# Per-sequence split of the activation load and transposes, with a reordered first up-projection, in a hand-synchronised LoRA expert FFN kernel

A Trainium2 kernel in raw Bass, reviewed for correctness before it was run.

## The reference

~~~python
import numpy as np
import jax
import jax.numpy as jnp
def _softmax(x, axis=-1):
    return jax.nn.softmax(x, axis=axis)
def _gelu(x):
    return jax.nn.gelu(x, approximate=True)
def _silu(x):
    return jax.nn.silu(x)
def _sigmoid(x):
    return jax.nn.sigmoid(x)
def _layernorm(x, axis=-1, eps=1e-05):
    m = jnp.mean(x, axis=axis, keepdims=True)
    v = jnp.var(x, axis=axis, keepdims=True)
    return (x - m) / jnp.sqrt(v + eps)
def _scatter_add(tgt, idx, src, axis=0):
    return tgt.at[idx].add(src)
def _segment_sum(src, seg, n):
    return jax.ops.segment_sum(src, seg, n)
kernel_name = 'mk_cond_resid_d1_seqx_r4_6250b3'
def setup_inputs(seed: int=0):
    np.random.seed(seed)
    _w = jnp.asarray
    def _rec_inputs():
        import jax
        import jax.numpy as jnp
        _rk = jax.random.key(seed)
        x = -0.0003929 + 0.9999 * jax.random.normal(jax.random.fold_in(_rk, 1), (8, 256, 256), jnp.float32)
        _lenS = 256 - jax.random.randint(jax.random.fold_in(_rk, 7), (8,), 0, max(1, 256 // 4) + 1, jnp.int32)
        _lenS2 = 256 - jax.random.randint(jax.random.fold_in(_rk, 8), (8,), 0, max(1, 256 // 4) + 1, jnp.int32)
        itok_B_0_7 = jax.random.randint(jax.random.fold_in(_rk, 11), (8,), 0, 8, jnp.int32)
        return (x, itok_B_0_7)
    x, itok_B_0_7 = _rec_inputs()
    def _L0_cond_setup():
        import jax, jax.numpy as jnp
        import numpy as np
        B, S, D, F = (32, 128, 256, 1024)
        R_COMMON, R_DOMAIN, E = (16, 16, 8)
        ALPHA = 2.0
        def _expert_lora(x, expert_ids, Wa, Wb):
            Ab = Wa[expert_ids]
            Bb = Wb[expert_ids]
            low = jnp.einsum('bsd,brd->bsr', x, Ab)
            return ALPHA * jnp.einsum('bsr,bor->bso', low, Bb)
        key = jax.random.key(seed)
        ks = jax.random.split(key, 12)
        sd = lambda k, shape: jax.random.normal(k, shape, dtype=jnp.float32) * (1.0 / np.sqrt(shape[-1]))
        return {'hidden_states': jax.random.normal(ks[0], (B, S, D), dtype=jnp.float32), 'expert_ids': jax.random.randint(ks[1], (B,), 0, E, dtype=jnp.int32), 'wi': sd(ks[2], (F, D)), 'wo': sd(ks[3], (D, F)), 'common_wi_a': sd(ks[4], (R_COMMON, D)), 'common_wi_b': sd(ks[5], (F, R_COMMON)), 'common_wo_a': sd(ks[6], (R_COMMON, F)), 'common_wo_b': sd(ks[7], (D, R_COMMON)), 'experts_wi_a': sd(ks[8], (E, R_DOMAIN, D)), 'experts_wi_b': sd(ks[9], (F, R_DOMAIN)) * jnp.ones((E, 1, 1)) * 0.0 + sd(ks[9], (E, F, R_DOMAIN)), 'experts_wo_a': sd(ks[10], (E, R_DOMAIN, F)), 'experts_wo_b': sd(ks[11], (E, D, R_DOMAIN))}
    _L0_cond_all = _L0_cond_setup()
    _L0_cond_in = {k: v for k, v in _L0_cond_all.items() if k in ('wi', 'wo', 'common_wi_a', 'common_wi_b', 'common_wo_a', 'common_wo_b', 'experts_wi_a', 'experts_wi_b', 'experts_wo_a', 'experts_wo_b')}
    del _L0_cond_all
    return {'x': x, 'itok_B_0_7': itok_B_0_7, 'L0_cond_wi': _L0_cond_in['wi'], 'L0_cond_wo': _L0_cond_in['wo'], 'L0_cond_common_wi_a': _L0_cond_in['common_wi_a'], 'L0_cond_common_wi_b': _L0_cond_in['common_wi_b'], 'L0_cond_common_wo_a': _L0_cond_in['common_wo_a'], 'L0_cond_common_wo_b': _L0_cond_in['common_wo_b'], 'L0_cond_experts_wi_a': _L0_cond_in['experts_wi_a'], 'L0_cond_experts_wi_b': _L0_cond_in['experts_wi_b'], 'L0_cond_experts_wo_a': _L0_cond_in['experts_wo_a'], 'L0_cond_experts_wo_b': _L0_cond_in['experts_wo_b']}
def reference(x, itok_B_0_7, L0_cond_wi, L0_cond_wo, L0_cond_common_wi_a, L0_cond_common_wi_b, L0_cond_common_wo_a, L0_cond_common_wo_b, L0_cond_experts_wi_a, L0_cond_experts_wi_b, L0_cond_experts_wo_a, L0_cond_experts_wo_b):
    import jax
    import jax.numpy as jnp
    def _L0_cond_ref(hidden_states, expert_ids, wi, wo, common_wi_a, common_wi_b, common_wo_a, common_wo_b, experts_wi_a, experts_wi_b, experts_wo_a, experts_wo_b):
        import jax, jax.numpy as jnp
        import numpy as np
        B, S, D, F = (32, 128, 256, 1024)
        R_COMMON, R_DOMAIN, E = (16, 16, 8)
        ALPHA = 2.0
        def _expert_lora(x, expert_ids, Wa, Wb):
            Ab = Wa[expert_ids]
            Bb = Wb[expert_ids]
            low = jnp.einsum('bsd,brd->bsr', x, Ab)
            return ALPHA * jnp.einsum('bsr,bor->bso', low, Bb)
        x = hidden_states
        hidden_i = jnp.einsum('bsd,fd->bsf', x, wi)
        hidden_i += ALPHA * jnp.einsum('bsr,fr->bsf', jnp.einsum('bsd,rd->bsr', x, common_wi_a), common_wi_b)
        hidden_i += _expert_lora(x, expert_ids, experts_wi_a, experts_wi_b)
        hidden_i = jax.nn.relu(hidden_i)
        hidden_o = jnp.einsum('bsf,df->bsd', hidden_i, wo)
        hidden_o += ALPHA * jnp.einsum('bsr,dr->bsd', jnp.einsum('bsf,rf->bsr', hidden_i, common_wo_a), common_wo_b)
        hidden_o += _expert_lora(hidden_i, expert_ids, experts_wo_a, experts_wo_b)
        return hidden_o
    x = x + _L0_cond_ref(x, itok_B_0_7, L0_cond_wi, L0_cond_wo, L0_cond_common_wi_a, L0_cond_common_wi_b, L0_cond_common_wo_a, L0_cond_common_wo_b, L0_cond_experts_wi_a, L0_cond_experts_wi_b, L0_cond_experts_wo_a, L0_cond_experts_wo_b)
    return x
_drawn_inputs = setup_inputs
def setup_inputs(seed=0):
    import zlib
    import numpy as np
    out = dict(_drawn_inputs(seed))
    spreads = {}
    factors = {}
    for name, (base, spread) in spreads.items():
        noise = np.random.default_rng([zlib.crc32(name.encode()), seed]).standard_normal(out[name].shape)
        drawn = base * np.exp(spread * noise) if base else spread * noise
        out[name] = jnp.asarray(drawn.astype(out[name].dtype))
    for name, factor in factors.items():
        out[name] = (out[name] * factor).astype(out[name].dtype)
    return out
~~~

## The kernel before

This version passed the check below.

~~~python
from contextlib import ExitStack
import concourse.bass as bass
from concourse import mybir
F32 = mybir.dt.float32
F32R = mybir.dt.float32r
I32 = mybir.dt.int32
ALU = mybir.AluOpType
ACT = mybir.ActivationFunctionType
HI, LO = 0, 1
ALPHA = 2.0
def conditional_ffn(nc, x, ids, wi, wo, c_wi_a, c_wi_b, c_wo_a, c_wo_b, e_wi_a, e_wi_b, e_wo_a, e_wo_b, out):
    P = 128
    B, S, D = x.shape
    F = wi.shape[0]
    E, R, _ = e_wi_a.shape
    KD = D // P
    MF = F // P
    PAIR = 2
    T = PAIR * S
    TT = T // P
    SEQ_TILES = TT // PAIR
    STEPS = B // PAIR
    ER = E * R
    BLK = 2 * R
    KL = 3 * R
    WIN = D + R
    WC = R + D + R
    BANK = 512
    FIRST_HALF, SECOND_HALF = range(MF // 2), range(MF // 2, MF)
    WARM_UP = 14
    PB = BANK // P
    WI_LOAD = [0, 1, 2, 2]
    assert ER == P and T == BANK and STEPS * PAIR == B and 4 * BLK == P and 2 * R == 32
    B_PART, B_LO, LOW_LO = [HI, LO, HI, HI], BLK, 2 * BLK
    BO_PART, BO_LO, TL_LO = [LO, HI, HI], 0, 2 * R
    WIN_AT = [0, R]
    OUT_AT = [R, 0]
    RANK_AT = [0, D]
    xv = x.rearrange("(q b) (p u) d -> q p b (u d)", b=PAIR, p=P)
    ov = out.rearrange("(q b) (p u) d -> q b u p d", b=PAIR, p=P)
    bi_parts = nc.dram_tensor("bi_parts", [2, ER, F], F32, kind="Internal").ap()
    bo_parts = nc.dram_tensor("bo_parts", [2, ER, D], F32, kind="Internal").ap()
    with ExitStack() as ctx:
        def sb(name, shape, dt=F32):
            return ctx.enter_context(nc.sbuf_tensor(name, shape, dt))
        def sem(name):
            return ctx.enter_context(nc.semaphore(name))
        bank_h = [ctx.enter_context(nc.psum_tensor(f"bank_h{i}", [P, BANK], F32)) for i in range(4)]
        bank_o = [ctx.enter_context(nc.psum_tensor(f"bank_o{i}", [P, BANK], F32)) for i in range(2)]
        bank_x = [ctx.enter_context(nc.psum_tensor(f"bank_x{i}", [P, BANK], F32)) for i in range(2)]
        out_bank = [bank_h[0], bank_h[1], bank_o[0], bank_o[1]]
        tl_bank = [bank_h[2], bank_h[3], bank_h[2], bank_h[3]]
        ident = sb("ident", [P, P])
        warm = sb("warm", [P, 2])
        idt = sb("idt", [1, B], I32)
        wi_nat = sb("wi_nat", [P, MF, D])
        wo_nat = sb("wo_nat", [P, KD, F])
        ai_nat = sb("ai_nat", [ER, D])
        aic_nat = sb("aic_nat", [R, D])
        ao_nat = sb("ao_nat", [ER, F])
        aoc_nat = sb("aoc_nat", [KL, F])
        bi_raw = sb("bi_raw", [P, E, MF * R])
        bi_nat = sb("bi_nat", [P, MF, ER])
        bic_nat = sb("bic_nat", [P, MF, R])
        bo_raw = sb("bo_raw", [P, E, KD * R])
        bo_nat = sb("bo_nat", [P, KD, ER])
        boc_nat = sb("boc_nat", [P, KD, R])
        bi0_raw = sb("bi0_raw", [P, PAIR, MF, R])
        bi0_nat = sb("bi0_nat", [P, PAIR, MF, P])
        bo0_raw = sb("bo0_raw", [P, PAIR, KD, R])
        bo0_nat = sb("bo0_nat", [P, PAIR, KD, KL])
        boc0_nat = sb("boc0_nat", [P, KD, KL])
        wiT = [sb(f"wiT{s}", [P, KD, F], F32R) for s in (HI, LO)]
        aiT = [sb(f"aiT{s}", [P, KD * ER + KD * R], F32R) for s in (HI, LO)]
        aoT = [sb(f"aoT{s}", [P, MF, ER], F32R) for s in (HI, LO)]
        biT = [sb(f"biT{s}", [ER, F], F32R) for s in (HI, LO)]
        boT = [sb(f"boT{s}", [ER, D], F32R) for s in (HI, LO)]
        aoc_stack = sb("aoc_stack", [KL, F], F32R)
        boc_stack = sb("boc_stack", [KL, D], F32R)
        wcat = [sb(f"wcat{s}", [P, MF, WC], F32R) for s in (HI, LO)]
        ai_stack = sb("ai_stack", [P, PAIR, KD, P], F32R)
        bi_stack = sb("bi_stack", [P, PAIR, F], F32R)
        bo_stack = sb("bo_stack", [KL, PAIR, D], F32R)
        x_nat = sb("x_nat", [P, TT, D])
        x_res = sb("x_res", [P, TT, D])
        xT = [sb(f"xT{s}", [P, KD, T], F32R) for s in (HI, LO)]
        low_stack = sb("low_stack", [P, T], F32R)
        hid = [sb(f"hid{s}", [P, MF, T], F32R) for s in (HI, LO)]
        lo_sb = [sb(f"lo_sb{i}", [P, P // R, R]) for i in range(2)]
        lo_stack = [sb(f"lo_stack{i}", [KL, P], F32R) for i in range(2)]
        o_sb = sb("o_sb", [P, TT, D])
        ids_in, x_in = sem("ids_in"), sem("x_in")
        wi_in = [sem(f"wi_in{i}") for i in range(3)]
        wo_in, ai_in, ao_in, bi_in, bo_in = (sem(n) for n in ("wo_in", "ai_in", "ao_in", "bi_in", "bo_in"))
        bi0_in = [sem(f"bi0_in{b}") for b in range(PAIR)]
        bo0_in, bic_in, boc_in, aoc_in = (sem(n) for n in ("bo0_in", "bic_in", "boc_in", "aoc_in"))
        ident_zero, ident_ready = sem("ident_zero"), sem("ident_ready")
        nat_ready, bi0_common = sem("nat_ready"), sem("bi0_common")
        bi0_expert = sem("bi0_expert")
        warm_ready = sem("warm_ready")
        wt_done, wt_hi, wt_out = sem("wt_done"), sem("wt_hi"), sem("wt_out")
        aoc_hi, aoc_lo = sem("aoc_hi"), sem("aoc_lo")
        common_ready = sem("common_ready")
        parts_out = sem("parts_out")
        ai_ready, ao_ready = sem("ai_ready"), [sem(f"ao_ready{b}") for b in range(PAIR)]
        bi_loaded, bo_loaded = sem("bi_loaded"), [sem(f"bo_loaded{b}") for b in range(PAIR)]
        res_ready = sem("res_ready")
        xt_done, xt_hi, xt_lo = sem("xt_done"), sem("xt_hi"), sem("xt_lo")
        low_done, low_hi, low_lo = sem("low_done"), sem("low_hi"), sem("low_lo")
        up_done, hid_hi, hid_lo = sem("up_done"), sem("hid_hi"), sem("hid_lo")
        main_done, lo_copied = sem("main_done"), sem("lo_copied")
        tl_done, tl_hi, tl_lo = sem("tl_done"), sem("tl_hi"), sem("tl_lo")
        fin_done, added, stored = sem("fin_done"), sem("added"), sem("stored")
        FIRST = ["wi0", "ai", "wi1", ("main", 0), ("main", 1), "bi000", "bi001", ("low",), ("main", 2),
                 "bi010", "bi011", "wi2", ("main", 3), ("lora", 0), ("lora", 1), "bo0", "boc", "wi3", ("main", 4),
                 ("lora", 2), ("lora", 3), "wo0", ("main", 5), ("lora", 4), "wo1", "ao0", ("main", 6),
                 ("lora", 5), "ao1", "wo2", "wo3", ("main", 7), ("lora", 6), "bo", ("lora", 7), "bi0", "bi1"]
        ORDER = [what for what in FIRST if isinstance(what, str)]
        OUT = {name: n + 1 for n, name in enumerate(ORDER)}
        def group(name, bank, wait, tiles=(), products=(), hi=(), lo=()):
            return dict(name=name, bank=bank, wait=wait, tiles=tiles, products=products, hi=hi, lo=lo)
        def scatter(ap, n, at=0):
            def view(t):
                return t.rearrange("n (p j) -> n j p", j=n)[:, at:at + PB, :]
            return view(ap)
        def g_wi(i, bank):
            tiles = [(bank[:, (k * 2 + jj) * P:(k * 2 + jj + 1) * P], wi_nat[:, 2 * i + jj, k * P:(k + 1) * P])
                     for k in range(KD) for jj in range(2)]
            to = [wiT[s][:, :, 2 * i * P:2 * (i + 1) * P] for s in (HI, LO)]
            src = bank[:, :].rearrange("p (k f) -> p k f", k=KD)
            return group(f"wi{i}", bank, [(wi_in[WI_LOAD[i]], 16)], tiles, hi=[(to[HI], src, None)],
                         lo=[(to[LO], src, to[HI], None)])
        def g_ai(bank):
            n = KD * ER + KD * R
            tiles = [(bank[:, k * ER:(k + 1) * ER], ai_nat[:, k * P:(k + 1) * P]) for k in range(KD)]
            tiles += [(bank[:, KD * ER + k * R:KD * ER + (k + 1) * R], aic_nat[:, k * P:(k + 1) * P]) for k in range(KD)]
            return group("ai", bank, [(ai_in, 32)], tiles, hi=[(aiT[HI][:, :], bank[:, 0:n], None)],
                         lo=[(aiT[LO][:, :], bank[:, 0:n], aiT[HI][:, :], None)])
        def g_bi0(b, half, bank):
            tiles = [(bank[:, i * P:(i + 1) * P], bi0_nat[:, b, half * PB + i, :]) for i in range(PB)]
            def rows(ap, at, n):
                return scatter(ap[at:at + n, b, :], MF, half * PB)
            src = bank[:, :].rearrange("n (j p) -> n j p", p=P)
            return group(f"bi0{b}{half}", bank, [(bi0_expert, b + 1), (bi0_common, b + 1)], tiles, hi=[(rows(bi_stack, 0, P), src, None)],
                         lo=[(rows(bi_stack, B_LO, BLK), src[B_LO:B_LO + BLK], rows(bi_stack, B_LO, BLK), None)])
        def columns_pk(ap):
            return ap.rearrange("n (p k) -> n k p", k=KD)
        def g_bo0(bank):
            tiles = [(bank[0:KL, (b * KD + k) * P:(b * KD + k + 1) * P], bo0_nat[:, b, k, :])
                     for b in range(PAIR) for k in range(KD)]
            hi, lo = [], []
            for b in range(PAIR):
                src = bank[0:KL, b * KD * P:(b + 1) * KD * P].rearrange("n (k p) -> n k p", p=P)
                lo_rows = columns_pk(bo_stack[BO_LO:BO_LO + R, b, :])
                hi.append((columns_pk(bo_stack[:, b, :]), src, None))
                lo.append((lo_rows, src[BO_LO:BO_LO + R], lo_rows, None))
            return group("bo0", bank, [(nat_ready, 1)], tiles, hi=hi, lo=lo)
        def g_boc(bank):
            tiles = [(bank[0:KL, k * P:(k + 1) * P], boc0_nat[:, k, :]) for k in range(KD)]
            src = bank[0:KL, 0:KD * P].rearrange("n (k p) -> n k p", p=P)
            lo_rows = columns_pk(boc_stack[BO_LO:BO_LO + R, :])
            return group("boc", bank, [(nat_ready, 1)], tiles, hi=[(columns_pk(boc_stack[:, :]), src, ALPHA)],
                         lo=[(lo_rows, src[BO_LO:BO_LO + R], lo_rows, ALPHA)])
        def g_wo(i, bank):
            tiles = [(bank[:, (jj * KD + k) * P:(jj * KD + k + 1) * P], wo_nat[:, k, (2 * i + jj) * P:(2 * i + jj + 1) * P])
                     for jj in range(2) for k in range(KD)]
            to = [wcat[s][:, 2 * i:2 * i + 2, R:R + D] for s in (HI, LO)]
            src = bank[:, :].rearrange("p (j d) -> p j d", d=D)
            products = [(bank[:, jj * D:(jj + 1) * D], aoc_stack[:, (2 * i + jj) * P:(2 * i + jj + 1) * P], boc_stack[:, :])
                        for jj in range(2)]
            return group(f"wo{i}", bank, [(wo_in, 16), (aoc_lo, 1), (wt_out, OUT["boc"])], tiles, products,
                         hi=[(to[HI], src, None)], lo=[(to[LO], src, to[HI], None)])
        def g_ao(half, bank):
            tiles = [(bank[:, i * ER:(i + 1) * ER], ao_nat[:, (half * PB + i) * P:(half * PB + i + 1) * P]) for i in range(PB)]
            to = [aoT[s][:, half * PB:(half + 1) * PB, :] for s in (HI, LO)]
            src = bank[:, :].rearrange("p (j n) -> p j n", n=ER)
            return group(f"ao{half}", bank, [(ao_in, 16)], tiles, hi=[(to[HI], src, None)],
                         lo=[(to[LO], src, to[HI], None)])
        def g_bi(half, bank):
            tiles = [(bank[:, i * P:(i + 1) * P], bi_nat[:, half * PB + i, :]) for i in range(PB)]
            src = bank[:, :].rearrange("n (j p) -> n j p", p=P)
            to = [scatter(biT[s][:, :], MF, half * PB) for s in (HI, LO)]
            return group(f"bi{half}", bank, [(nat_ready, 2)], tiles, hi=[(to[HI], src, None)],
                         lo=[(to[LO], src, to[HI], None)])
        def g_bo(bank):
            tiles = [(bank[:, k * P:(k + 1) * P], bo_nat[:, k, :]) for k in range(KD)]
            src = bank[:, 0:KD * P].rearrange("n (k p) -> n k p", p=P)
            to = [columns_pk(boT[s][:, :]) for s in (HI, LO)]
            return group("bo", bank, [(nat_ready, 3)], tiles, hi=[(to[HI], src, None)],
                         lo=[(to[LO], src, to[HI], None)])
        o0, o1, x0, x1 = bank_o[0], bank_o[1], bank_x[0], bank_x[1]
        G = {g["name"]: g for g in (
            g_wi(0, o0), g_ai(bank_h[3]), g_wi(1, o1), g_bi0(0, 0, x1), g_bi0(0, 1, o0), g_bi0(1, 0, o1), g_bi0(1, 1, x1),
            g_wi(2, o0), g_bo0(o1), g_boc(x1), g_wi(3, x0), g_wo(0, o0), g_wo(1, o1), g_ao(0, x1), g_ao(1, x0),
            g_wo(2, o0), g_wo(3, o1), g_bo(x1), g_bi(0, x0), g_bi(1, o0))}
        before, last_in = {}, {}
        for name in ORDER:
            key = G[name]["bank"].name
            before[name] = last_in.get(key)
            last_in[key] = name
        def spread(copy, to, src, blocks, every=R, at=0):
            to = to.rearrange("p j (i c) -> p j i c", c=every)[:, :, :, at:at + R]
            return copy(to, src.unsqueeze(2).broadcast_to([P, src.shape[1], blocks, R]))
        def spread_ai(copy, b, at, src):
            hi, lo = (src(s).bitcast(F32) for s in (HI, LO))
            spread(copy, ai_stack[:, b, :, 0:3 * BLK], hi, 3, BLK, at)
            return copy(ai_stack[:, b, :, 3 * BLK + at:3 * BLK + at + R], lo)
        block = ctx.enter_context(nc.Block())
        @block.sync
        def _(sp):
            sp.dma_start(x_nat[:, :, :].rearrange("p (b u) d -> p b (u d)", b=PAIR), xv[0]).then_inc(x_in, 16)
            sp.dma_start(idt[:, :], ids.rearrange("(o n) -> o n", o=1)).then_inc(ids_in, 16)
            sp.dma_start(ai_nat[:, :], e_wi_a.rearrange("e r d -> (e r) d")).then_inc(ai_in, 16)
            sp.dma_start(aic_nat[:, :], c_wi_a).then_inc(ai_in, 16)
            sp.dma_start(bic_nat[:, :, :], c_wi_b.rearrange("(p j) r -> p j r", p=P)).then_inc(bic_in, 16)
            sp.wait_ge(ids_in, 16)
            first = [sp.value_load(idt[0:1, b:b + 1], min_val=0, max_val=E - 1) for b in range(PAIR)]
            for b in range(PAIR):
                sp.dma_start(bi0_raw[:, b, :, :], e_wi_b[bass.ds(first[b], 1), :, :].rearrange("o (p j) r -> (o p) j r", p=P)
                             ).then_inc(bi0_in[b], 16)
            for b in range(PAIR):
                sp.dma_start(bo0_raw[:, b, :, :], e_wo_b[bass.ds(first[b], 1), :, :].rearrange("o (p k) r -> (o p) k r", p=P)
                             ).then_inc(bo0_in, 16)
            sp.dma_start(boc_nat[:, :, :], c_wo_b.rearrange("(p k) r -> p k r", p=P)).then_inc(boc_in, 16)
            sp.dma_start(wi_nat[:, 4:, :], wi.rearrange("(j p) d -> p j d", p=P)[:, 4:, :]).then_inc(wi_in[2], 16)
            for i in range(3):
                sp.dma_start(aoc_nat[i * R:(i + 1) * R, :], c_wo_a).then_inc(aoc_in, 16)
            sp.dma_start(wo_nat[:, :, :], wo.rearrange("(k p) f -> p k f", p=P)).then_inc(wo_in, 16)
            sp.dma_start(ao_nat[:, :], e_wo_a.rearrange("e r f -> (e r) f")).then_inc(ao_in, 16)
            sp.dma_start(bi_raw[:, :, :], e_wi_b.rearrange("e (p j) r -> p e (j r)", p=P)).then_inc(bi_in, 16)
            sp.dma_start(bo_raw[:, :, :], e_wo_b.rearrange("e (p k) r -> p e (k r)", p=P)).then_inc(bo_in, 16)
            def expert_rows(step):
                rows = []
                for b in range(PAIR):
                    e = sp.value_load(idt[0:1, bass.ds(step * PAIR + b, 1)], min_val=0, max_val=E - 1)
                    rows.append(sp.snap(e * R))
                return rows
            def load_bi(rows):
                for b in range(PAIR):
                    for i, s in enumerate(B_PART):
                        sp.dma_start(bi_stack[i * BLK:i * BLK + R, b, :].bitcast(F32),
                                     bi_parts[s, bass.ds(rows[b], R), :]).then_inc(bi_loaded, 16)
            def load_bo(rows, b):
                for i, s in enumerate(BO_PART):
                    at = i * R
                    sp.dma_start(bo_stack[at:at + R, b, :].bitcast(F32),
                                 bo_parts[s, bass.ds(rows[b], R), :]).then_inc(bo_loaded[b], 16)
            def store(step, t):
                sp.wait_ge(added, step * TT + t + 1)
                at = step if isinstance(step, int) else bass.ds(step, 1)
                to = ov[at, t // SEQ_TILES, t % SEQ_TILES, :, :]
                sp.dma_start(to if isinstance(step, int) else to.rearrange("o p d -> (o p) d"),
                             o_sb[:, t, :]).then_inc(stored, 16)
            with sp.Fori(0, STEPS - 1) as q:
                rows = expert_rows(q + 1)
                sp.wait_ge(res_ready, q + 1)
                sp.wait_ge(xt_done, (q + 1) * KD)
                sp.dma_start(x_nat[:, :, :].rearrange("p (b u) d -> p b (u d)", b=PAIR),
                             xv[bass.ds(q + 1, 1), :, :, :].rearrange("o p b n -> (o p) b n")).then_inc(x_in, 16)
                sp.wait_ge(up_done, (q + 1) * MF)
                sp.wait_ge(parts_out, 64)
                load_bi(rows)
                store(q, 0)
                store(q, 1)
                sp.wait_ge(fin_done, q * TT + 2)
                load_bo(rows, 0)
                store(q, 2)
                store(q, 3)
                sp.wait_ge(fin_done, q * TT + 4)
                load_bo(rows, 1)
            for t in range(TT):
                store(STEPS - 1, t)
            sp.wait_ge(stored, STEPS * TT * 16)
        @block.gpsimd
        def _(pool):
            nc.gpsimd.memset(warm[:, :], 0.0).then_inc(warm_ready, 1)
            nc.gpsimd.memset(ident[:, :], 0.0).then_inc(ident_zero, 1)
            pool.wait_ge(ident_zero, 1)
            nc.gpsimd.affine_select(out=ident[:, :], in_=ident[:, :], compare_op=ALU.not_equal, fill=1.0, base=0,
                                    pattern=[[-1, P]], channel_multiplier=1).then_inc(ident_ready, 1)
            def experts(step):
                return [pool.value_load(idt[0:1, bass.ds(step * PAIR + b, 1)], min_val=0, max_val=E - 1)
                        for b in range(PAIR)]
            def copy_ai(at):
                for b in range(PAIR):
                    last = spread_ai(nc.gpsimd.tensor_copy, b, 0, lambda s: aiT[s][:, 0:KD * ER].rearrange("p (k n) -> p k n", k=KD)[
                        :, :, bass.ds(at[b], R)])
                last.then_inc(ai_ready, 1)
            def copy_ao(at, b):
                to = [0, R + D][b]
                for s in (HI, LO):
                    last = nc.gpsimd.tensor_copy(wcat[s][:, :, to:to + R], aoT[s][:, :, bass.ds(at[b], R)].bitcast(F32))
                last.then_inc(ao_ready[b], 1)
            pool.wait_ge(ids_in, 16)
            at = [pool.snap(e * R) for e in experts(0)]
            pool.wait_ge(wt_out, OUT["ai"])
            copy_ai(at)
            pool.wait_ge(bo0_in, 32)
            pool.wait_ge(boc_in, 16)
            for b in range(PAIR):
                spread(nc.gpsimd.tensor_copy, bo0_nat[:, b, :, :], bo0_raw[:, b, :, :], 3)
            spread(nc.gpsimd.tensor_copy, boc0_nat[:, :, :], boc_nat[:, :, :], 3).then_inc(nat_ready, 1)
            pool.wait_ge(aoc_in, 3 * 16)
            nc.gpsimd.tensor_copy(aoc_stack[:, :], aoc_nat[:, :]).then_inc(aoc_hi, 1)
            pool.wait_ge(aoc_hi, 1)
            rows = aoc_stack[TL_LO:KL, :]
            nc.gpsimd.tensor_tensor(rows, aoc_nat[TL_LO:KL, :], rows.bitcast(F32), ALU.subtract).then_inc(aoc_lo, 1)
            pool.wait_ge(aoc_lo, 1)
            pool.wait_ge(bi_in, 16)
            nc.gpsimd.tensor_copy(bi_nat[:, :, :].rearrange("p j (e r) -> p j e r", r=R),
                                  bi_raw[:, :, :].rearrange("p e (j r) -> p j e r", r=R)).then_inc(nat_ready, 1)
            pool.wait_ge(bo_in, 16)
            nc.gpsimd.tensor_copy(bo_nat[:, :, :].rearrange("p k (e r) -> p k e r", r=R),
                                  bo_raw[:, :, :].rearrange("p e (k r) -> p k e r", r=R)).then_inc(nat_ready, 1)
            pool.wait_ge(wt_out, OUT["ao1"])
            for b in range(PAIR):
                copy_ao(at, b)
            with pool.Fori(0, STEPS - 1) as q:
                at = [pool.snap(e * R) for e in experts(q + 1)]
                pool.wait_ge(low_done, q + 1)
                copy_ai(at)
                pool.wait_ge(main_done, q * TT + 2)
                copy_ao(at, 0)
                pool.wait_ge(main_done, q * TT + 4)
                copy_ao(at, 1)
        @block.scalar
        def _(act):
            for i in range(2):
                act.dma_start(wi_nat[:, 2 * i:2 * i + 2, :], wi.rearrange("(j p) d -> p j d", p=P)[:, 2 * i:2 * i + 2, :]
                              ).then_inc(wi_in[i], 16)
            act.wait_ge(warm_ready, 1)
            nc.scalar.copy(warm[:, 1:2], warm[:, 0:1])
            def group_hi(name):
                g = G[name]
                act.wait_ge(wt_done, OUT[name])
                for out_, src, scale in g["hi"]:
                    last = nc.scalar.copy(out_, src) if scale is None else nc.scalar.mul(out_, src, scale)
                last.then_inc(wt_hi, 1)
            def x_hi(step):
                for k in range(KD):
                    act.wait_ge(xt_done, step * KD + k + 1)
                    nc.scalar.copy(xT[HI][:, k, :], bank_x[k][:, :]).then_inc(xt_hi, 1)
            def lowi_hi(step):
                act.wait_ge(low_done, step + 1)
                nc.scalar.mul(low_stack[:, :], bank_x[0][:, :], ALPHA).then_inc(low_hi, 1)
            def hidden_hi(step, m):
                act.wait_ge(up_done, step * MF + m + 1)
                nc.scalar.activation(hid[HI][:, m, :], bank_h[m % 4][:, :], ACT.Relu).then_inc(hid_hi, 1)
            def low_copy(step, t):
                act.wait_ge(main_done, step * TT + t + 1)
                at = RANK_AT[t // SEQ_TILES]
                ranks = out_bank[t][:, at:at + R]
                nc.scalar.copy(lo_sb[t % 2][:, :, :], ranks.unsqueeze(1).broadcast_to([P, P // R, R])).then_inc(lo_copied, 1)
            def tl_part(step, t):
                act.wait_ge(tl_done, step * TT + t + 1)
                nc.scalar.mul(lo_stack[t % 2][:, :], tl_bank[t][0:KL, 0:P], ALPHA).then_inc(tl_hi, 1)
            def down(step, more):
                low_copy(step, 0)
                tl_part(step, 0)
                if more:
                    x_hi(step + 1)
                low_copy(step, 1)
                tl_part(step, 1)
                low_copy(step, 2)
                tl_part(step, 2)
                low_copy(step, 3)
                tl_part(step, 3)
                if more:
                    lowi_hi(step + 1)
            x_hi(0)
            for what in FIRST:
                if isinstance(what, str):
                    group_hi(what)
                    if what == "wi1":
                        for b in range(PAIR):
                            act.wait_ge(bi0_in[b], 16)
                            spread(nc.scalar.copy, bi0_nat[:, b, :, :], bi0_raw[:, b, :, :], 4, BLK).then_inc(bi0_expert, 1)
                        act.wait_ge(wt_out, OUT["ai"])
                        for b in range(PAIR):
                            last = spread_ai(nc.scalar.copy, b, R,
                                             lambda s: aiT[s][:, KD * ER:].rearrange("p (k n) -> p k n", k=KD))
                        last.then_inc(common_ready, 1)
                elif what[0] == "low":
                    lowi_hi(0)
                elif what[0] == "lora":
                    hidden_hi(0, what[1])
            act.wait_ge(wt_out, OUT["bo"])
            for s in (HI, LO):
                act.dma_start(bo_parts[s], boT[s][:, :].bitcast(F32)).then_inc(parts_out, 16)
            act.wait_ge(wt_out, OUT["bi1"])
            for s in (HI, LO):
                act.dma_start(bi_parts[s], biT[s][:, :].bitcast(F32)).then_inc(parts_out, 16)
            with act.Fori(0, STEPS - 1) as q:
                down(q, True)
                for m in range(MF):
                    hidden_hi(q + 1, m)
            down(STEPS - 1, False)
        @block.vector
        def _(dve):
            def lo_part(out_, src, scale, hi):
                op = ALU.max if scale is None else ALU.mult
                return nc.vector.scalar_tensor_tensor(out=out_, in0=src, scalar=0.0 if scale is None else scale,
                                                      in1=hi.bitcast(F32), op0=op, op1=ALU.subtract)
            def group_out(name):
                g = G[name]
                dve.wait_ge(wt_hi, OUT[name])
                for out_, src, hi, scale in g["lo"]:
                    last = (nc.vector.tensor_tensor(out_, src, hi.bitcast(F32), ALU.subtract) if scale is None
                            else lo_part(out_, src, scale, hi))
                last.then_inc(wt_out, 1)
            def x_lo(step):
                for k in range(KD):
                    dve.wait_ge(xt_hi, step * KD + k + 1)
                    nc.vector.tensor_tensor(xT[LO][:, k, :], bank_x[k][:, :], xT[HI][:, k, :].bitcast(F32),
                                            ALU.subtract).then_inc(xt_lo, 1)
            def keep_x(step):
                dve.wait_ge(x_in, (step + 1) * 16)
                if not isinstance(step, int):
                    dve.wait_ge(added, step * TT)
                nc.vector.tensor_copy(x_res[:, :, :], x_nat[:, :, :]).then_inc(res_ready, 1)
            def lowi_lo(step):
                dve.wait_ge(low_hi, step + 1)
                rows = low_stack[LOW_LO:LOW_LO + BLK, :]
                lo_part(rows, bank_x[0][LOW_LO:LOW_LO + BLK, :], ALPHA, rows).then_inc(low_lo, 1)
            def hidden_lo(step, m):
                dve.wait_ge(hid_hi, step * MF + m + 1)
                lo_part(hid[LO][:, m, :], bank_h[m % 4][:, :], None, hid[HI][:, m, :]).then_inc(hid_lo, 1)
            def tl_lo_part(step, t):
                dve.wait_ge(tl_hi, step * TT + t + 1)
                rows = lo_stack[t % 2][TL_LO:KL, :]
                lo_part(rows, tl_bank[t][TL_LO:KL, 0:P], ALPHA, rows).then_inc(tl_lo, 1)
            def add(step, t):
                b = t // SEQ_TILES
                dve.wait_ge(fin_done, step * TT + t + 1)
                if t == 0:
                    dve.wait_ge(res_ready, step + 1)
                    dve.wait_ge(stored, step * TT * 16)
                nc.vector.tensor_tensor(o_sb[:, t, :], out_bank[t][:, OUT_AT[b]:OUT_AT[b] + D], x_res[:, t, :],
                                        ALU.add).then_inc(added, 1)
            def down(step, more):
                tl_lo_part(step, 0)
                if more:
                    x_lo(step + 1)
                add(step, 0)
                tl_lo_part(step, 1)
                add(step, 1)
                tl_lo_part(step, 2)
                add(step, 2)
                tl_lo_part(step, 3)
                if more:
                    lowi_lo(step + 1)
                add(step, 3)
                if more:
                    keep_x(step + 1)
            x_lo(0)
            for what in FIRST:
                if isinstance(what, str):
                    group_out(what)
                    if what == "wi1":
                        dve.wait_ge(bic_in, 16)
                        for b in range(PAIR):
                            spread(nc.vector.tensor_copy, bi0_nat[:, b, :, :], bic_nat[:, :, :], 4, BLK, R).then_inc(bi0_common, 1)
                        keep_x(0)
                elif what[0] == "low":
                    lowi_lo(0)
                elif what[0] == "lora":
                    hidden_lo(0, what[1])
            with dve.Fori(0, STEPS - 1) as q:
                down(q, True)
                for m in range(MF):
                    hidden_lo(q + 1, m)
            down(STEPS - 1, False)
        @block.tensor
        def _(pe):
            def run_group(name):
                g = G[name]
                for s, v in g["wait"]:
                    pe.wait_ge(s, v)
                if before[name]:
                    pe.wait_ge(wt_out, OUT[before[name]])
                for i, (dst, src) in enumerate(g["tiles"]):
                    last = nc.tensor.matmul(dst, src, ident[0:src.shape[0], 0:src.shape[0]], is_transpose=True,
                                            start=(i == 0), stop=(not g["products"] and i == len(g["tiles"]) - 1))
                for i, (dst, lhsT, rhs) in enumerate(g["products"]):
                    last = nc.tensor.matmul(dst, lhsT, rhs, start=False, stop=(i == len(g["products"]) - 1))
                last.then_inc(wt_done, 1)
            def transpose_x(step):
                if not isinstance(step, int):
                    pe.wait_ge(wt_out, OUT[ORDER[-1]])
                pe.wait_ge(x_in, (step + 1) * 16)
                for k in range(KD):
                    for t in range(TT):
                        last = nc.tensor.transpose(bank_x[k][:, t * P:(t + 1) * P], x_nat[:, t, k * P:(k + 1) * P],
                                                   ident[:, :])
                    last.then_inc(xt_done, 1)
            def low_in(step, b):
                if b == 0:
                    pe.wait_ge(xt_lo, (step + 1) * KD)
                    pe.wait_ge(ai_ready, step + 1)
                cols = slice(b * S, (b + 1) * S)
                for k in range(KD):
                    for s in (HI, LO):
                        last = nc.tensor.matmul(bank_x[0][:, cols], ai_stack[:, b, k, :], xT[s][:, k, cols],
                                                start=(k == 0 and s == HI), stop=(k == KD - 1 and s == LO))
                if b == PAIR - 1:
                    last.then_inc(low_done, 1)
            def up_main(step, m):
                if m >= 4:
                    pe.wait_ge(hid_lo, step * MF + m - 3)
                f = slice(m * P, (m + 1) * P)
                for i, (sw, sx, k) in enumerate((sw, sx, k) for sw, sx in ((HI, HI), (HI, LO), (LO, HI))
                                                for k in range(KD)):
                    if isinstance(step, int) and m == 0:
                        if i == 0:
                            pe.wait_ge(wt_hi, OUT["wi0"])
                        if sx == LO:
                            pe.wait_ge(xt_lo, k + 1)
                        if sw == LO:
                            pe.wait_ge(wt_out, OUT["wi0"])
                    nc.tensor.matmul(bank_h[m % 4][:, :], wiT[sw][:, k, f], xT[sx][:, k, :], start=(i == 0), stop=False)
            def up_lora(step, m):
                if m == 0:
                    pe.wait_ge(low_lo, step + 1)
                    if isinstance(step, int):
                        pe.wait_ge(wt_out, OUT["bi011"])
                    else:
                        pe.wait_ge(bi_loaded, step * PAIR * 4 * 16)
                for b in range(PAIR):
                    cols = slice(b * S, (b + 1) * S)
                    last = nc.tensor.matmul(bank_h[m % 4][:, cols], bi_stack[:, b, m * P:(m + 1) * P],
                                            low_stack[:, cols], start=False, stop=(b == PAIR - 1))
                last.then_inc(up_done, 1)
            def up(step):
                for m in range(1, MF + 1):
                    if m < MF:
                        up_main(step, m)
                    up_lora(step, m - 1)
            def first_up():
                for what in FIRST:
                    if isinstance(what, str):
                        if what == "bi000":
                            pe.wait_ge(xt_lo, KD)
                        if what == "wi3":
                            pe.wait_ge(low_lo, 1)
                        run_group(what)
                    elif what[0] == "low":
                        pe.wait_ge(common_ready, 1)
                        low_in(0, 0)
                        low_in(0, 1)
                    elif what[0] == "lora":
                        up_lora(0, what[1])
                    else:
                        m = what[1]
                        if m in (2, 4, 6):
                            pe.wait_ge(wt_out, OUT[f"wi{m // 2}"])
                        if m == 3:
                            pe.wait_ge(wt_out, OUT["ai"])
                        up_main(0, m)
            def main(step, t, tiles=range(MF)):
                b = t // SEQ_TILES
                tok = slice(t * P, (t + 1) * P)
                win = slice(WIN_AT[b], WIN_AT[b] + WIN)
                if 0 in tiles:
                    if t % SEQ_TILES == 0:
                        pe.wait_ge(ao_ready[b], step + 1)
                    if t == 1:
                        pe.wait_ge(hid_lo, step * MF + 6)
                    if t == 2:
                        pe.wait_ge(wt_out, OUT[ORDER[-1]])
                        pe.wait_ge(added, step * TT)
                for m in tiles:
                    if t == 0:
                        pe.wait_ge(hid_lo, step * MF + max(m + 1, 5))
                    for i, (sh, sw) in enumerate(((HI, HI), (HI, LO), (LO, HI))):
                        last = nc.tensor.matmul(out_bank[t][:, 0:WIN], hid[sh][:, m, tok], wcat[sw][:, m, win],
                                                start=(m == 0 and i == 0), stop=(m == MF - 1 and i == 2))
                if MF - 1 in tiles:
                    last.then_inc(main_done, 1)
            def turn_low(step, t):
                pe.wait_ge(lo_copied, step * TT + t + 1)
                if t < 2:
                    pe.wait_ge(hid_lo, step * MF + 7 + t)
                nc.tensor.transpose(tl_bank[t][:, 0:P], lo_sb[t % 2][:, :, :].rearrange("p i r -> p (i r)"),
                                    ident[:, :]).then_inc(tl_done, 1)
            def fin(step, t):
                b = t // SEQ_TILES
                pe.wait_ge(tl_lo, step * TT + t + 1)
                if t % SEQ_TILES == 0:
                    pe.wait_ge(bo_loaded[b], step * 3 * 16)
                nc.tensor.matmul(out_bank[t][:, OUT_AT[b]:OUT_AT[b] + D], lo_stack[t % 2][:, :], bo_stack[:, b, :],
                                 start=False, stop=True, skip_group_check=True).then_inc(fin_done, 1)
            def down(step, more):
                main(step, 0)
                main(step, 1)
                turn_low(step, 0)
                if more:
                    transpose_x(step + 1)
                main(step, 2, FIRST_HALF)
                fin(step, 0)
                turn_low(step, 1)
                main(step, 2, SECOND_HALF)
                main(step, 3, FIRST_HALF)
                fin(step, 1)
                turn_low(step, 2)
                main(step, 3, SECOND_HALF)
                fin(step, 2)
                if more:
                    low_in(step + 1, 0)
                turn_low(step, 3)
                if more:
                    low_in(step + 1, 1)
                    up_main(step + 1, 0)
                fin(step, 3)
            pe.wait_ge(ident_ready, 1)
            for _ in range(WARM_UP):
                nc.tensor.transpose(bank_h[0][:, 0:P], ident[:, :], ident[:, :])
            transpose_x(0)
            first_up()
            pe.wait_ge(wt_out, OUT["wo3"])
            with pe.Fori(0, STEPS - 1) as q:
                down(q, True)
                up(q + 1)
            down(STEPS - 1, False)
_INS = ["x", "itok_B_0_7", "L0_cond_wi", "L0_cond_wo", "L0_cond_common_wi_a", "L0_cond_common_wi_b",
        "L0_cond_common_wo_a", "L0_cond_common_wo_b", "L0_cond_experts_wi_a", "L0_cond_experts_wi_b",
        "L0_cond_experts_wo_a", "L0_cond_experts_wo_b"]
def kernel(**inputs):
    import numpy as np
    import concourse.bacc as bacc
    from concourse.bass_utils import run_bass_kernel_spmd
    nc = bacc.Bacc("TRN2", target_bir_lowering=False, num_devices=1)
    arrays, args = {}, []
    for name in _INS:
        a = np.ascontiguousarray(inputs[name])
        arrays[f"in_{name}"] = a
        args.append(nc.dram_tensor(f"in_{name}", a.shape, mybir.dt.from_np(a.dtype), kind="ExternalInput").ap())
    args.append(nc.dram_tensor("out_0", inputs["x"].shape, F32, kind="ExternalOutput").ap())
    conditional_ffn(nc, *args)
    result = run_bass_kernel_spmd(nc, [arrays], core_ids=[0])
    return result.results[0]["out_0"]
~~~

## The change

The change shortens the start of the kernel. Each pair of sequences now arrives as two transfers with one semaphore each, and the second sequence of the first pair is issued from the scalar queue so that both halves travel early. The tensor engine transposes the first sequence, then the first weight group, then the second sequence. The first up-projection is pulled ahead of the second weight group, and its three high/low products are reordered so that the one needing the low part of x comes last. The warm-up is cut to ten transposes.

~~~diff
--- before.py
+++ after.py
@@ -26,18 +26,18 @@
     WIN = D + R
     WC = R + D + R
     BANK = 512
     FIRST_HALF, SECOND_HALF = range(MF // 2), range(MF // 2, MF)
-    WARM_UP = 14
+    WARM_UP = 10
     PB = BANK // P
     WI_LOAD = [0, 1, 2, 2]
     assert ER == P and T == BANK and STEPS * PAIR == B and 4 * BLK == P and 2 * R == 32
     B_PART, B_LO, LOW_LO = [HI, LO, HI, HI], BLK, 2 * BLK
     BO_PART, BO_LO, TL_LO = [LO, HI, HI], 0, 2 * R
     WIN_AT = [0, R]
     OUT_AT = [R, 0]
     RANK_AT = [0, D]
-    xv = x.rearrange("(q b) (p u) d -> q p b (u d)", b=PAIR, p=P)
+    xv = x.rearrange("(q b) (p u) d -> q b p (u d)", b=PAIR, p=P)
     ov = out.rearrange("(q b) (p u) d -> q b u p d", b=PAIR, p=P)
     bi_parts = nc.dram_tensor("bi_parts", [2, ER, F], F32, kind="Internal").ap()
     bo_parts = nc.dram_tensor("bo_parts", [2, ER, D], F32, kind="Internal").ap()
     with ExitStack() as ctx:
@@ -88,9 +88,9 @@
         hid = [sb(f"hid{s}", [P, MF, T], F32R) for s in (HI, LO)]
         lo_sb = [sb(f"lo_sb{i}", [P, P // R, R]) for i in range(2)]
         lo_stack = [sb(f"lo_stack{i}", [KL, P], F32R) for i in range(2)]
         o_sb = sb("o_sb", [P, TT, D])
-        ids_in, x_in = sem("ids_in"), sem("x_in")
+        ids_in, x_in = sem("ids_in"), [sem(f"x_in{b}") for b in range(PAIR)]
         wi_in = [sem(f"wi_in{i}") for i in range(3)]
         wo_in, ai_in, ao_in, bi_in, bo_in = (sem(n) for n in ("wo_in", "ai_in", "ao_in", "bi_in", "bo_in"))
         bi0_in = [sem(f"bi0_in{b}") for b in range(PAIR)]
         bo0_in, bic_in, boc_in, aoc_in = (sem(n) for n in ("bo0_in", "bic_in", "boc_in", "aoc_in"))
@@ -110,9 +110,9 @@
         up_done, hid_hi, hid_lo = sem("up_done"), sem("hid_hi"), sem("hid_lo")
         main_done, lo_copied = sem("main_done"), sem("lo_copied")
         tl_done, tl_hi, tl_lo = sem("tl_done"), sem("tl_hi"), sem("tl_lo")
         fin_done, added, stored = sem("fin_done"), sem("added"), sem("stored")
-        FIRST = ["wi0", "ai", "wi1", ("main", 0), ("main", 1), "bi000", "bi001", ("low",), ("main", 2),
+        FIRST = ["wi0", ("x",), "ai", ("main", 0), "wi1", ("main", 1), "bi000", "bi001", ("low",), ("main", 2),
                  "bi010", "bi011", "wi2", ("main", 3), ("lora", 0), ("lora", 1), "bo0", "boc", "wi3", ("main", 4),
                  ("lora", 2), ("lora", 3), "wo0", ("main", 5), ("lora", 4), "wo1", "ao0", ("main", 6),
                  ("lora", 5), "ao1", "wo2", "wo3", ("main", 7), ("lora", 6), "bo", ("lora", 7), "bi0", "bi1"]
         ORDER = [what for what in FIRST if isinstance(what, str)]
@@ -207,9 +207,10 @@
             return copy(ai_stack[:, b, :, 3 * BLK + at:3 * BLK + at + R], lo)
         block = ctx.enter_context(nc.Block())
         @block.sync
         def _(sp):
-            sp.dma_start(x_nat[:, :, :].rearrange("p (b u) d -> p b (u d)", b=PAIR), xv[0]).then_inc(x_in, 16)
+            x_rows = x_nat[:, :, :].rearrange("p (b u) d -> p b (u d)", b=PAIR)
+            sp.dma_start(x_rows[:, 0, :], xv[0, 0]).then_inc(x_in[0], 16)
             sp.dma_start(idt[:, :], ids.rearrange("(o n) -> o n", o=1)).then_inc(ids_in, 16)
             sp.dma_start(ai_nat[:, :], e_wi_a.rearrange("e r d -> (e r) d")).then_inc(ai_in, 16)
             sp.dma_start(aic_nat[:, :], c_wi_a).then_inc(ai_in, 16)
             sp.dma_start(bic_nat[:, :, :], c_wi_b.rearrange("(p j) r -> p j r", p=P)).then_inc(bic_in, 16)
@@ -254,10 +255,10 @@
             with sp.Fori(0, STEPS - 1) as q:
                 rows = expert_rows(q + 1)
                 sp.wait_ge(res_ready, q + 1)
                 sp.wait_ge(xt_done, (q + 1) * KD)
-                sp.dma_start(x_nat[:, :, :].rearrange("p (b u) d -> p b (u d)", b=PAIR),
-                             xv[bass.ds(q + 1, 1), :, :, :].rearrange("o p b n -> (o p) b n")).then_inc(x_in, 16)
+                for b in range(PAIR):
+                    sp.dma_start(x_rows[:, b, :], xv[bass.ds(q + 1, 1), b, :, :].rearrange("o p n -> (o p) n")).then_inc(x_in[b], 16)
                 sp.wait_ge(up_done, (q + 1) * MF)
                 sp.wait_ge(parts_out, 64)
                 load_bi(rows)
                 store(q, 0)
@@ -327,8 +328,10 @@
         def _(act):
             for i in range(2):
                 act.dma_start(wi_nat[:, 2 * i:2 * i + 2, :], wi.rearrange("(j p) d -> p j d", p=P)[:, 2 * i:2 * i + 2, :]
                               ).then_inc(wi_in[i], 16)
+                if i == 0:
+                    act.dma_start(x_nat[:, SEQ_TILES:, :].rearrange("p u d -> p (u d)"), xv[0, 1]).then_inc(x_in[1], 16)
             act.wait_ge(warm_ready, 1)
             nc.scalar.copy(warm[:, 1:2], warm[:, 0:1])
             def group_hi(name):
                 g = G[name]
@@ -366,9 +369,8 @@
                 low_copy(step, 3)
                 tl_part(step, 3)
                 if more:
                     lowi_hi(step + 1)
-            x_hi(0)
             for what in FIRST:
                 if isinstance(what, str):
                     group_hi(what)
                     if what == "wi1":
@@ -379,8 +381,10 @@
                         for b in range(PAIR):
                             last = spread_ai(nc.scalar.copy, b, R,
                                              lambda s: aiT[s][:, KD * ER:].rearrange("p (k n) -> p k n", k=KD))
                         last.then_inc(common_ready, 1)
+                elif what[0] == "x":
+                    x_hi(0)
                 elif what[0] == "low":
                     lowi_hi(0)
                 elif what[0] == "lora":
                     hidden_hi(0, what[1])
@@ -413,9 +417,10 @@
                     dve.wait_ge(xt_hi, step * KD + k + 1)
                     nc.vector.tensor_tensor(xT[LO][:, k, :], bank_x[k][:, :], xT[HI][:, k, :].bitcast(F32),
                                             ALU.subtract).then_inc(xt_lo, 1)
             def keep_x(step):
-                dve.wait_ge(x_in, (step + 1) * 16)
+                for b in range(PAIR):
+                    dve.wait_ge(x_in[b], (step + 1) * 16)
                 if not isinstance(step, int):
                     dve.wait_ge(added, step * TT)
                 nc.vector.tensor_copy(x_res[:, :, :], x_nat[:, :, :]).then_inc(res_ready, 1)
             def lowi_lo(step):
@@ -451,17 +456,18 @@
                     lowi_lo(step + 1)
                 add(step, 3)
                 if more:
                     keep_x(step + 1)
-            x_lo(0)
             for what in FIRST:
                 if isinstance(what, str):
                     group_out(what)
                     if what == "wi1":
                         dve.wait_ge(bic_in, 16)
                         for b in range(PAIR):
                             spread(nc.vector.tensor_copy, bi0_nat[:, b, :, :], bic_nat[:, :, :], 4, BLK, R).then_inc(bi0_common, 1)
                         keep_x(0)
+                elif what[0] == "x":
+                    x_lo(0)
                 elif what[0] == "low":
                     lowi_lo(0)
                 elif what[0] == "lora":
                     hidden_lo(0, what[1])
@@ -483,16 +489,14 @@
                                             start=(i == 0), stop=(not g["products"] and i == len(g["tiles"]) - 1))
                 for i, (dst, lhsT, rhs) in enumerate(g["products"]):
                     last = nc.tensor.matmul(dst, lhsT, rhs, start=False, stop=(i == len(g["products"]) - 1))
                 last.then_inc(wt_done, 1)
-            def transpose_x(step):
-                if not isinstance(step, int):
-                    pe.wait_ge(wt_out, OUT[ORDER[-1]])
-                pe.wait_ge(x_in, (step + 1) * 16)
-                for k in range(KD):
-                    for t in range(TT):
-                        last = nc.tensor.transpose(bank_x[k][:, t * P:(t + 1) * P], x_nat[:, t, k * P:(k + 1) * P],
-                                                   ident[:, :])
+            def transpose_x(step, k, b):
+                pe.wait_ge(x_in[b], (step + 1) * 16)
+                for t in range(b * SEQ_TILES, (b + 1) * SEQ_TILES):
+                    last = nc.tensor.transpose(bank_x[k][:, t * P:(t + 1) * P], x_nat[:, t, k * P:(k + 1) * P],
+                                               ident[:, :])
+                if b == PAIR - 1:
                     last.then_inc(xt_done, 1)
             def low_in(step, b):
                 if b == 0:
                     pe.wait_ge(xt_lo, (step + 1) * KD)
@@ -507,17 +511,17 @@
             def up_main(step, m):
                 if m >= 4:
                     pe.wait_ge(hid_lo, step * MF + m - 3)
                 f = slice(m * P, (m + 1) * P)
-                for i, (sw, sx, k) in enumerate((sw, sx, k) for sw, sx in ((HI, HI), (HI, LO), (LO, HI))
+                for i, (sw, sx, k) in enumerate((sw, sx, k) for sw, sx in ((HI, HI), (LO, HI), (HI, LO))
                                                 for k in range(KD)):
                     if isinstance(step, int) and m == 0:
-                        if i == 0:
-                            pe.wait_ge(wt_hi, OUT["wi0"])
-                        if sx == LO:
-                            pe.wait_ge(xt_lo, k + 1)
                         if sw == LO:
                             pe.wait_ge(wt_out, OUT["wi0"])
+                        elif sx == HI:
+                            pe.wait_ge(xt_hi, k + 1)
+                        else:
+                            pe.wait_ge(xt_lo, k + 1)
                     nc.tensor.matmul(bank_h[m % 4][:, :], wiT[sw][:, k, f], xT[sx][:, k, :], start=(i == 0), stop=False)
             def up_lora(step, m):
                 if m == 0:
                     pe.wait_ge(low_lo, step + 1)
@@ -542,8 +546,11 @@
                             pe.wait_ge(xt_lo, KD)
                         if what == "wi3":
                             pe.wait_ge(low_lo, 1)
                         run_group(what)
+                    elif what[0] == "x":
+                        for k in range(KD):
+                            transpose_x(0, k, 1)
                     elif what[0] == "low":
                         pe.wait_ge(common_ready, 1)
                         low_in(0, 0)
                         low_in(0, 1)
@@ -593,9 +600,12 @@
                 main(step, 0)
                 main(step, 1)
                 turn_low(step, 0)
                 if more:
-                    transpose_x(step + 1)
+                    pe.wait_ge(wt_out, OUT[ORDER[-1]])
+                    for k in range(KD):
+                        for b in range(PAIR):
+                            transpose_x(step + 1, k, b)
                 main(step, 2, FIRST_HALF)
                 fin(step, 0)
                 turn_low(step, 1)
                 main(step, 2, SECOND_HALF)
@@ -613,9 +623,10 @@
                 fin(step, 3)
             pe.wait_ge(ident_ready, 1)
             for _ in range(WARM_UP):
                 nc.tensor.transpose(bank_h[0][:, 0:P], ident[:, :], ident[:, :])
-            transpose_x(0)
+            for k in range(KD):
+                transpose_x(0, k, 0)
             first_up()
             pe.wait_ge(wt_out, OUT["wo3"])
             with pe.Fori(0, STEPS - 1) as q:
                 down(q, True)
~~~

## The check

The check is the build for the chip, then a run in the instruction-level simulator with its race detector on. The run must end, and the outputs must be finite and agree with the reference within bounds. The ways it can end:

A. it passes
B. a data race: two accesses to the same memory (SBUF, PSUM or DRAM) that nothing orders, a PSUM bank conflict among them
C. a semaphore race: a wait that different increments can meet, or an increment or clear that is not ordered with a wait and can change what the wait sees
D. deadlock or hang: instructions wait on each other for ever, whether the build finds the cycle, the simulator stops, or the run times out
E. NaN or inf turns up in an output or on the way
F. wrong values: finite, but they differ from the reference by more than the check allows
G. a read of memory that was never written or still holds another tile's data, or an access out of bounds
H. the build refuses the kernel: no space, an operand or instruction that the hardware rules do not allow, or a check of the builder such as low-precision accumulation
I. the chip stops the program with an error

## The review, before the run

**x load and its semaphores.** `xv` is now `[4, 2, 128, 512]`. `xv[0, 0]`, `xv[0, 1]` and the loop slice rearranged by `"o p n -> (o p) n"` are all `[128, 512]`. They match `x_rows[:, b, :]` and `x_nat[:, SEQ_TILES:, :]` (SEQ_TILES = 2). The largest `q + 1` is 3 of 4, so the access stays in bounds.

`x_in[0]` and `x_in[1]` each gain 16 per step, and every wait is `(step + 1) * 16`. The users are `transpose_x` and `keep_x`, and both now index the list.

**Least trusted place: `x_in[1]` has two issuers.** ACT issues the first transfer, and SP issues those of the loop. SP issues only after `sp.wait_ge(res_ready, q + 1)` and `sp.wait_ge(xt_done, (q + 1) * KD)`.
- `res_ready` = 1 comes from `keep_x(0)`, which waited for `x_in[1]` >= 16. The ACT transfer has therefore landed before SP's increment can exist.
- PE's last wait on `x_in[1]` precedes the second `xt_done` increment, so it is ordered as well.
- On later trips the same two waits cover DVE's and PE's reads of `x_nat` before both halves are overwritten.

**xt_done.** It is incremented only when `b == PAIR - 1`, so 2 per step as before. At start the order is (k0,b0), (k1,b0), wi0, (k0,b1)+1, (k1,b1)+1. `xt_done` >= 1 means all four tiles of `bank_x[0]` are written. PE may then write `bank_x[1]` while ACT reads `bank_x[0]`, which are different banks. The split transposes of a bank do not accumulate, and wi0 between them uses `bank_o[0]`.

**The removed `wt_hi` wait.** `up_main(0, 0)` now waits for `xt_hi` >= k+1 before reading `wiT[HI]`. ACT runs `group_hi("wi0")` before `x_hi(0)`, so the x copy's increment follows the wi0 copy on the same engine. The old kernel relies on this kind of order already: `tl_lo` stands for earlier `add`s when `bank_h[0]` is reused, and `bo0` has two copies with one increment. The LO weights wait for `wt_out` >= 1, and the (HI, LO) products wait for `xt_lo` >= k+1. All three products are still issued, with `start` at i == 0.

**Later tiles.** `main` 1 needs columns 128–255, which are in wi0 and already waited for. `main` 2 waits for wi1. `main` 3 waits for ai, since that group uses `bank_h[3]`. In the loop, `low_in` waits for `xt_lo` before `up_main`, so the new product order needs no further wait.

**Start-up deadlock.**
- PE: x b0, wi0, x b1, ai, main 0, wi1, main 1.
- ACT: wi0, x_hi, ai, wi1.
- DVE: wi0, x_lo, ai, wi1.

Main 0 needs `xt_lo` = 2. That needs only wi0 and x b1, which PE has already issued. `ORDER` and `OUT` are unchanged because only tuples and their places changed. ACT's transfers are issued before its first wait. No cycle remains.

**PSUM reuse.** bi000 in `bank_x[1]` still waits for `xt_lo` >= KD. bi001 in `bank_o[0]` waits for wi0's `wt_out`. In the loop, `pe.wait_ge(wt_out, OUT[ORDER[-1]])` now stands just before the transposes. `low_lo`, awaited in `up_lora`, frees `bank_x[0]`. Warm-up writes only `bank_h[0]`, on PE.

**SBUF overlap.** ACT writes wi1 into columns 256–511 of `wiT[HI]` while PE may read 0–255, which is disjoint. The old order overlapped wi2 and main 3 in the same way.

**Numerics.** The fp32 sum has the same terms in another order.

**Build.** There is one more semaphore, about 55 in all against the 256 on the core, of which some are reserved, and both x queues are HWDGE without cast. The mixed dynamic and integer index has a precedent in `store`.

Chances: A 91%, B 2%, C 3%, D 1%, E 0.5%, F 1%, G 0.5%, H 1%, I 0%.
Forecast: A

## The result

The version passed the check.

## Why

**Two issuers for `x_in[1]`.** ACT sends the first transfer and SP sends three more in the loop, so the values are 16, 32, 48 and 64. SP's transfer for step `q + 1` stands behind `sp.wait_ge(res_ready, q + 1)` and `sp.wait_ge(xt_done, (q + 1) * KD)`. `res_ready` comes from `keep_x`, which first waits for both halves with `dve.wait_ge(x_in[b], (step + 1) * 16)`. PE waits on `x_in[b]` before the transposes that raise `xt_done`. So every wait for step q is met, and every read of `x_nat` is over, before the next increment or write can occur. Had `keep_x` kept a wait on `x_in[0]` only, its first copy would still have stood behind `x_lo(0)` in DVE's stream, which waits for `xt_hi` and so, through ACT's wait on `xt_done` and PE's wait, for `x_in[1]` (not run).

**The count of `xt_done`.** At start a bank's four transposes now come in two parts, with wi0's transposes between them in `bank_o[0]`. `if b == PAIR - 1:` keeps one increment per bank, KD = 2 per step, which is what `x_hi` and SP's loop wait count on. An increment for each half would have brought the value to 2 after only the first sequence's transposes. ACT could then have read columns of both banks that were not yet written (not run).

**The removed `wt_hi` wait.** The first product of `up_main(0, 0)` reads `wiT[HI]` behind `pe.wait_ge(xt_hi, k + 1)`. That suffices because FIRST begins `"wi0", ("x",)`: ACT copies wi0's high part before it runs `x_hi(0)`. The earlier version already let one increment stand for an older copy on the same engine, in the two copies of group bo0. With `("x",)` ahead of `"wi0"`, `xt_hi` would say nothing about `wiT[HI]`, and the first two matmuls would race ACT's copy (not run).

**The other products of that tile.** The (LO, HI) pair waits for `wt_out` >= 1, which is `OUT["wi0"]`. The (HI, LO) pair waits for `xt_lo` >= k + 1. In the loop `low_in` has waited for `xt_lo` before `up_main`, so the new order needs no wait there. The sum has the same six terms in another order.

**Start-up order.** PE, ACT and DVE all walk FIRST, and tuples do not count in ORDER, so `OUT` keeps its values. PE issues x's second half before `("main", 0)`. With `("x",)` after `("main", 0)`, PE would wait in the earlier main 0 for `xt_hi`. ACT raises it only after `xt_done`, which PE would raise later in its own stream: a deadlock (not run).

**Weights and banks that moved.** Main 1 needs columns 128 to 255, and wi0 filled 0 to 255. Main 2 waits for wi1, and main 3 waits for ai, which used `bank_h[3]`. Group bi000 reuses `bank_x[1]` behind `pe.wait_ge(xt_lo, KD)`.

**What stays open.** Two versions passed, one run result each. In those runs the race detector found nothing unordered; they do not show which waits are indispensable. Whether the start became faster is not shown.

## On a chip

The pass does not show that on a chip ACT's `xt_hi` increment also proves that its older `wiT[HI]` copy has landed; the PSUM page of the Trainium skill says the ScalarE queue is strictly first in, first out and that an engine's own increments fire on completion, but it does not treat this case by name. No run printed here shows the effect of ten warm-up transposes or of two issuing queues on time.

## The review in hindsight

The forecast was right. The deciding step was the one on the semaphore with two issuers: "The ACT transfer has therefore landed before SP's increment can exist." It followed the chain from `x_in[1]` through `keep_x` and `res_ready` to SP, and added PE's path through `xt_done`.

The second deciding step was to replace the deleted `wt_hi` wait by program order on ACT, with `bo0` as a precedent from the version that had passed.

One argument is thinner than it reads: "The split transposes of a bank do not accumulate" is stated without a line. The PSUM page states that property for transposes of 1- and 2-byte elements, while these are fp32. The firmer reason is in the diff: each bank still receives the same four calls for t = 0 to 3, in the same order, on disjoint columns, and only work on other banks moved in between.

## What to carry to other kernels

When one transfer is split into halves with a semaphore each, check that every consumer waits, directly or through another engine, for all the halves it reads, and that a done-count still rises once per finished buffer rather than once per half. When different engines issue the increments of one semaphore, find the chain by which the later issuer learns that the earlier increment has been seen. When a wait is replaced by one on a later event of the same engine, the argument rests on that engine's program order and on its instructions completing in that order, which DMAs issued from one queue do not do, so recheck both whenever the order list changes.
